# A change to a kernel

A Trainium2 kernel in Tile for eight cores. Each change is traced through the code before it is run; then its result is given, and at the end why.

## The inputs

From the reference program:

~~~python
kernel_name = 'mk_adj_preln_d4_adj_r2_753952'
~~~

The reference program's inputs, by name, type and shape, before any split over the cores:

~~~text
x: bfloat16 [1354, 256]
adj: bfloat16 [1354, 1354]
L0_gnn_Wq: bfloat16 [256, 256]
L0_gnn_bq: bfloat16 [256]
L0_gnn_Wk: bfloat16 [256, 256]
L0_gnn_bk: bfloat16 [256]
L0_gnn_Wv: bfloat16 [256, 256]
L0_gnn_bv: bfloat16 [256]
L1_gnn_W_sa: bfloat16 [256, 256]
L1_gnn_a_sa: bfloat16 [1, 512]
L1_gnn_W_gcnb: bfloat16 [256, 256]
L1_gnn_b_gcnb: bfloat16 [256]
L1_gnn_Wa: bfloat16 [1, 512]
L1_gnn_ba: bfloat16 [1]
L1_gnn_Wb: bfloat16 [1, 512]
L1_gnn_bb: bfloat16 [1]
L2_gnn_W: bfloat16 [256, 256]
L2_gnn_b: bfloat16 [256]
L3_gnn_W: bfloat16 [256, 256]
L3_gnn_U: bfloat16 [256, 256]
~~~

## The kernel

This version passes the check below.

~~~python
import numpy as np
import ml_dtypes
import concourse.bass as bass
from concourse import mybir
BF = mybir.dt.bfloat16
F32 = mybir.dt.float32
AF = mybir.ActivationFunctionType
OP = mybir.AluOpType
AX = mybir.AxisListType
N, D, NC = 1354, 256, 8
Q = 170
NT = (96, 74)
WT = (96, 80)
NCH = (6, 5)
C0 = (0, 6)
C = 11
BIG = 1.0e30
VW = 258
BANKS = ((0, 3), (3, 3), (6, 3), (9, 2))
SBANKS = ((0, 3), (3, 3), (6, 2), (8, 2), (10, 1))
TBANKS = (((0, 5), (5, 5), (10, 1)), ((0, 6), (6, 5)))
ALL = [list(range(NC))]
def input_shard_spec():
    return {}
def _slot_tables():
    pad = np.zeros((128, C), np.float32)
    p = np.arange(128)
    r, a = p // 16, p % 16
    for c in range(5):
        l = 96 + 5 * a + c
        pad[(l >= Q) | (r * Q + l >= N), 6 + c] = -BIG
    own = np.zeros((240, C, Q), np.float32)
    for i in range(Q):
        a_i, c_i = (i // 6, i % 6) if i < 96 else ((i - 96) // 5, 6 + (i - 96) % 5)
        own[112 + a_i, c_i, i] = 1.0
    bf = ml_dtypes.bfloat16
    return pad.astype(bf), own.astype(bf)
def kernel(tc, ins, outs):
    with tc.manual_schedule():
        _body(tc, ins, outs)
def _body(tc, ins, outs):
    nc = tc.nc
    out = outs[0]
    pe, dve, act, pool, sp = nc.tensor, nc.vector, nc.scalar, nc.gpsimd, nc.sync
    pad_np, own_np = _slot_tables()
    pad_d = nc.inline_tensor(pad_np, name="padtab")
    own_d = nc.inline_tensor(own_np, name="owntab")
    pid = sp.partition_id()
    why = "partition_id is 0..7"
    def within(v, lo, hi):
        return nc.s_assert_within(v, lo, hi, skip_runtime_bounds_check_because=why)
    row0 = sp.snap(pid * Q)
    row1 = sp.snap(pid * Q + 96)
    row2 = within(sp.snap(pid * Q + 164 - (pid // 7) * 6), 164, 1348)
    with tc.sbuf_pool(name="sb", bufs=1) as sb, tc.psum_pool(name="ps", bufs=1) as ps:
        def S(shape, dt, name):
            return sb.tile(shape, dt, name=name)
        def bank(name, dt=F32):
            return ps.tile([128, 512 if dt == F32 else 1024], dt, name=name, tag="st", bufs=5)
        def small(name, dt=F32):
            return ps.tile([128, 512 if dt == F32 else 1024], dt, name=name, tag="sm", bufs=3)
        xt = S([96, 2, D], BF, "xt")
        sp.dma_start(out=xt[0:96, 0, :], in_=ins["x"][bass.ds(row0, 96), :])
        sp.dma_start(out=xt[0:68, 1, :], in_=ins["x"][bass.ds(row1, 68), :])
        sp.dma_start(out=xt[68:74, 1, :], in_=ins["x"][bass.ds(row2, 6), :])
        W = {}
        def wtile(nm):
            W[nm] = S([128, 2, D], BF, nm + "_s")
        def loadw(nm, eng):
            if nm not in W:
                wtile(nm)
            eng.dma_start(out=W[nm][:], in_=ins[nm][:, :].rearrange("(k p) f -> p k f", p=128))
        def loadr(nm, n, eng):
            W[nm] = S([1, n], BF, nm + "_s")
            src = ins[nm]
            src = src[:].unsqueeze(0) if len(src.shape) == 1 else src[:, :]
            eng.dma_start(out=W[nm][:], in_=src)
        loadw("L0_gnn_Wq", act)
        loadw("L0_gnn_Wk", act)
        bqc = S([128, 2], BF, "bqc")
        act.dma_start(out=bqc[:], in_=ins["L0_gnn_bq"][:].rearrange("(k p) -> p k", p=128))
        warm_src = S([128, 512], BF, "warm_src")
        dve.memset(warm_src[:], 0.0)
        warm_act = S([1, 2], F32, "warm_act")
        act.activation(warm_act[:, 0:1], warm_src[0:1, 0:1], AF.Exp)
        def warm(n, cols=512):
            w = small("warm")
            for _ in range(n):
                pe.matmul(w[:, 0:cols], warm_src[:, 0:128], warm_src[:, 0:cols], start=True, stop=True)
        loadw("L0_gnn_Wv", act)
        ident = S([128, 128], BF, "ident")
        onesb = S([128, 176], BF, "onesb")
        mhalf = S([128, 2], F32, "mhalf")
        pool.memset(onesb[:], 1.0)
        pool.affine_select(ident[:], onesb[:, 0:128], pattern=[[-1, 128]], compare_op=OP.is_equal,
                           fill=0.0, base=0, channel_multiplier=1)
        pool.memset(mhalf[:], -0.5)
        onesf = S([1, 1], F32, "onesf")
        pool.memset(onesf[:], 1.0)
        ident2 = S([128, 128], BF, "ident2")
        dve.tensor_scalar(ident2[:], ident[:], 2.0, None, OP.mult)
        adjn = S([96, 2, NC * Q], BF, "adjn")
        pool.memset(adjn[:, :, N:NC * Q], 0.0)
        adj = ins["adj"]
        sp.dma_start(out=adjn[0:96, 0, 0:N], in_=adj[bass.ds(row0, 96), :])
        sp.dma_start(out=adjn[0:68, 1, 0:N], in_=adj[bass.ds(row1, 68), :])
        sp.dma_start(out=adjn[68:74, 1, 0:N], in_=adj[bass.ds(row2, 6), :])
        padc = S([128, C], BF, "padc")
        sp.dma_start(out=padc[:], in_=pad_d[:, :])
        loadw("L1_gnn_W_sa", sp)
        loadw("L2_gnn_W", sp)
        bvb = S([96, D], BF, "bvb")
        sp.dma_start(out=bvb[:], in_=ins["L0_gnn_bv"][:].unsqueeze(0).to_broadcast([96, D]))
        wcol = S([128, 3, 4], BF, "wcol")
        loadr("L1_gnn_ba", 1, sp)
        loadr("L1_gnn_bb", 1, sp)
        hn = [S([96, 2, D], BF, f"hn{i}") for i in range(4)]
        yn = S([96, 2, D], BF, "yn")
        ht = {i: S([128, 2, 176], BF, f"ht{i}") for i in (0, 1, 3)}
        gh = [[S([128, NCH[t], VW if i in (0, 3) else D], BF, f"gh{i}{t}") for t in range(2)] for i in range(4)]
        vn = {i: S([96, 2, D], BF, f"vn{i}") for i in (0, 3)}
        gt0 = [S([128, 2, NC, WT[t]], BF, f"gta{t}") for t in range(2)]
        gt3 = [S([128, 2, NC, WT[t]], BF, f"gtd{t}") for t in range(2)]
        go = [S([NT[t], NC, D], BF, f"go{t}") for t in range(2)]
        vn1 = S([96, 2, VW], BF, "vn1")
        gv1 = [S([128, NCH[t], VW], BF, f"gv1{t}") for t in range(2)]
        srn = S([96, 2], F32, "srn")
        gsr = [S([128, NCH[t], 1], F32, f"gsr{t}") for t in range(2)]
        er = S([96, 2], F32, "er")
        rs2 = S([96, 2], F32, "rs2")
        gr2 = [S([128, NCH[t], 1], F32, f"gr2{t}") for t in range(2)]
        dr = S([96, 2], F32, "dr")
        adjb = [S([96, 2, NC, WT[t]], BF, f"adjb{t}") for t in range(2)]
        pool.memset(ht[0][:, :, Q:176], 0.0)
        for t in range(2):
            pool.memset(adjb[1][:, t, :, 74:80], 0.0)
        pool.memset(hn[0][64:96, 1, :], 0.0)
        pool.memset(vn[0][64:96, 1, :], 0.0)
        for t in range(2):
            pool.memset(gh[0][t][:, :, D:VW], 1.0)
        warm(6)
        shared = [g[:, :, 0:D] for gg in gh for g in gg] + [g[:] for g in gt0 + gt3 + go] + [g[:] for g in gv1 + gsr + gr2]
        with tc.collective(replica_groups=ALL, sems=16, shared_outs=shared) as cc:
            sem = list(cc.sems)
            nsem = [0]
            def send(dst, src, pattern, acquire, **sizes):
                s = sem[nsem[0]]
                nsem[0] += 1
                kw = {"sizes": sizes} if sizes else {}
                inc = cc.remote_dma_broadcast_einops(dst, src, remote_sem=s, repeat=pattern, **kw)
                return (s, inc, acquire)
            def send_all(calls):
                s = sem[nsem[0]]
                total, acquires = 0, []
                for f in calls:
                    i0 = nsem[0]
                    _, inc, acq = f()
                    nsem[0] = i0
                    total += inc
                    acquires += acq
                nsem[0] += 1
                return [(s, total, acquires)]
            def arrive(*tokens):
                for s, inc, acquire in tokens:
                    cc.wait_inc(s, inc, acquire=acquire)
            def send_rows(g, h, t):
                w = WT[t]
                return send(g[t][:, :, 0:D], h[0:w, t, :], "R (a c) f -> S (R a) c f", [g[t][:, :, 0:D]], a=16, c=NCH[t])
            def send_t(g, h, t):
                return send(g[t][:], h[:, :, t * 96:t * 96 + WT[t]], "R p k f -> S p k R f", [g[t][:]])
            def key_t(g, k, c):
                t = 0 if c < 6 else 1
                return g[t][:, k].rearrange("p r f -> p (r f)")[:, c - C0[t]::NCH[t]]
            def key_n(g, c):
                t = 0 if c < 6 else 1
                return g[t][:, c - C0[t]]
            ln = {}
            def layernorm(i, src, pre, post, mid=None):
                st, mv, ve, rs, xc = [], [], [], [], []
                ln[i] = (xc, rs)
                for t in range(2):
                    st.append(S([96, 6], F32, f"st{i}{t}"))
                    mv.append(S([96, 2], F32, f"mv{i}{t}"))
                    ve.append(S([96, 1], F32, f"ve{i}{t}"))
                    rs.append(S([96, 1], F32, f"rs{i}{t}"))
                    xc.append(S([96, D], F32, f"xc{i}{t}"))
                def stats(t):
                    dve.bn_stats(st[t][0:NT[t]], src[0:NT[t], t, :])
                def rstd(t):
                    n = NT[t]
                    dve.bn_aggr(mv[t][0:n], st[t][0:n])
                    dve.tensor_scalar(ve[t][0:n], mv[t][0:n, 1:2], 1e-5, None, OP.add)
                    pool.tensor_tensor(rs[t][0:n], ve[t][0:n], mhalf[0:n, 0:1], OP.pow)
                def center(t):
                    n = NT[t]
                    dve.tensor_scalar(xc[t][0:n], src[0:n, t, :], mv[t][0:n, 0:1], 0.0, OP.subtract, OP.max)
                pre(0)
                stats(0)
                rstd(0)
                center(0)
                pre(1)
                stats(1)
                act.mul(hn[i][0:96, 0, :], xc[0][:], rs[0][:])
                send0 = post(0)
                rstd(1)
                if send0:
                    send0()
                center(1)
                if mid:
                    mid()
                dve.tensor_scalar(hn[i][0:74, 1, :], xc[1][0:74], rs[1][0:74], None, OP.mult)
                send1 = post(1)
                if send1:
                    send1()
            def transpose_own(i, t, eng):
                n = NT[t]
                pt = small(f"pt{i}{t}", BF)
                v = pt[:, 0:192].rearrange("p (k f) -> p k f", k=2)
                for k in range(2):
                    pe.transpose(v[:, k, 0:n], hn[i][0:n, t, k * 128:k * 128 + 128], ident[0:n, 0:n])
                dst = ht[i][:, :, t * 96:t * 96 + n]
                if eng is act:
                    act.copy(dst, v[:, :, 0:n])
                else:
                    dve.tensor_copy(dst, v[:, :, 0:n])
            def col_of(row_ap, n, p, off):
                for j in range(n):
                    pe.matmul(p[:, off + j:off + j + 1], row_ap[:, j * 128:(j + 1) * 128], onesb[0:1, 0:1],
                              start=True, stop=True, skip_group_check=True)
            def transpose_w(w, dst, tag, late=False):
                p = small(tag, BF)
                v = p[:, 0:512].rearrange("p (k f) -> p k f", k=2)
                for dk in range(2):
                    for ek in range(2):
                        pe.transpose(v[:, dk, ek * 128:ek * 128 + 128], w[:, ek, dk * 128:dk * 128 + 128], ident[:])
                if late:
                    return lambda: act.copy(dst[:], v)
                act.copy(dst[:], v)
            def matw(lw, rw, dst, scale, tag):
                p = bank(tag)
                v = p[:].rearrange("p (k f) -> p k f", k=2)
                for dk in range(2):
                    for ek in range(2):
                        pe.matmul(v[:, dk, :], lw[:, ek, dk * 128:dk * 128 + 128], rw[:, ek, :],
                                  start=(dk == 0 and ek == 0), stop=(dk == 1 and ek == 1), skip_group_check=True)
                act.mul(dst[:], v, scale)
            def queries(m, hT, t, tag, eng, bias=None):
                n = NT[t]
                p = small(f"{tag}p{t}")
                v = p[:, 0:2 * n].rearrange("p (k f) -> p k f", k=2)
                g = S([128, 2, n], BF, f"{tag}{t}")
                for mk in range(2):
                    for k in range(2):
                        pe.matmul(v[:, mk, :], m[:, k, mk * 128:mk * 128 + 128], hT[:, k, t * 96:t * 96 + n],
                                  start=(mk == 0 and k == 0), stop=(k == 1), skip_group_check=True)
                if bias is None:
                    (act.copy if eng is act else dve.tensor_copy)(g[:], v)
                else:
                    for mk in range(2):
                        if eng is act:
                            act.activation(g[:, mk, :], v[:, mk, :], AF.Identity, bias=bias[:, mk:mk + 1])
                        else:
                            dve.tensor_scalar(g[:, mk, :], v[:, mk, :], bias[:, mk:mk + 1], None, OP.add)
                return g
            def values(i, w, t, p):
                n = NT[t]
                for k in range(2):
                    pe.matmul(p[0:n, t * D:t * D + D], ht[i][:, k, t * 96:t * 96 + n], w[:, k, :],
                              start=(t == 0 and k == 0), stop=(k == 1), skip_group_check=True)
            def values_out(i, t, p, eng):
                n = NT[t]
                (act.copy if eng is act else dve.tensor_copy)(vn[i][0:n, t, :], p[0:n, t * D:t * D + D])
            Wq, Wk = W["L0_gnn_Wq"], W["L0_gnn_Wk"]
            m0 = S([128, 2, D], BF, "m0")
            matw(Wq, Wk, m0, 1.0 / 16.0, "m0p")
            wvT = S([128, 2, D], BF, "wvT")
            c0 = S([128, 2], F32, "c0")
            e_t0, e_h1, e_h2, e_t3 = [], [], [], []
            adjt = S([128, C, Q], BF, "adjt")
            def adj_blocks(t):
                n = NT[t]
                v = adjn[0:n, t, :].rearrange("p (r f) -> p r f", r=NC)
                dve.tensor_copy(adjb[0][0:n, t], v[:, :, 0:96])
                dve.tensor_copy(adjb[1][0:n, t, :, 0:74], v[:, :, 96:Q])
            adjp = [bank(f"adjp{b}", BF) for b in range(4)]
            def adj_tr(b, t):
                c_, nch = BANKS[b]
                n = NT[t]
                for j in range(nch):
                    kt = 0 if c_ + j < 6 else 1
                    src = adjb[kt][0:n, t].rearrange("p r f -> p (r f)")[:, c_ + j - C0[kt]::NCH[kt]]
                    pe.transpose(adjp[b][:, j * Q + t * 96:j * Q + t * 96 + n], src, ident[0:n, 0:n])
            def adj_evac(b, eng):
                c_, nch = BANKS[b]
                d = adjt[:, c_:c_ + nch, :]
                s = adjp[b][:, 0:nch * Q].rearrange("p (c f) -> p c f", f=Q)
                (act.copy if eng is act else dve.tensor_copy)(d, s)
            c0p = small("c0p")
            def post0(t):
                transpose_own(0, t, act)
                if t == 0:
                    wv_out()
                    for m in range(2):
                        for k in range(2):
                            pe.matmul(c0p[:, m:m + 1], Wk[:, k, m * 128:m * 128 + 128], bqc[:, k:k + 1],
                                      start=(m == 0 and k == 0), stop=(m == 1 and k == 1), skip_group_check=True)
                    warm(1)
                else:
                    adj_tr(2, 0)
                    adj_tr(3, 0)
                return lambda: e_t0.append(send_t(gt0, ht[0], t))
            def mid0():
                adj_blocks(0)
                adj_tr(0, 0)
                adj_tr(1, 0)
                warm(1, 256)
            wv_out = transpose_w(W["L0_gnn_Wv"], wvT, "wvp", True)
            warm(2)
            layernorm(0, xt, lambda t: None, post0, mid0)
            adj_blocks(1)
            act.mul(c0[:], c0p[:, 0:2], 1.0 / 16.0)
            adj_tr(0, 1)
            adj_tr(1, 1)
            adj_evac(0, dve)
            adj_evac(1, act)
            g0 = [queries(m0, ht[0], 0, "g0", dve, c0)]
            adj_tr(2, 1)
            adj_tr(3, 1)
            adj_evac(2, dve)
            adj_evac(3, act)
            g0.append(queries(m0, ht[0], 1, "g0", act, c0))
            vp0 = small("vp0")
            for t in range(2):
                values(0, wvT, t, vp0)
            for t in range(2):
                values_out(0, t, vp0, act)
            e_h0 = send_all([lambda t=t: send_rows(gh[0], vn[0], t) for t in range(2)])
            late = ("L1_gnn_W_gcnb", "L3_gnn_W", "L3_gnn_U")
            for nm in late:
                wtile(nm)
                pool.memset(W[nm][:, 0, 0:1], 0.0)
            adjc = S([128, 11, 176], BF, "adjc")
            pool.memset(adjc[:, :, 0:6], 0.0)
            pool.memset(adjc[:, :, 170:176], 1.0)
            pool.memset(adjc[:, 10, :], 0.0)
            ownt = S([128, C, Q], BF, "ownt")
            pool.memset(ownt[:, 0, 0:1], 0.0)
            pool.memset(wcol[:, :, 0:1], 0.0)
            for j, nm in enumerate(("L1_gnn_a_sa", "L1_gnn_Wa", "L1_gnn_Wb")):
                sp.dma_start(out=wcol[:, j, :], in_=ins[nm][:, :].rearrange("o (j p) -> p (o j)", p=128))
            for nm in late:
                loadw(nm, sp)
            loadr("L1_gnn_b_gcnb", D, sp)
            loadr("L2_gnn_b", D, sp)
            sp.dma_start(out=ownt[:], in_=own_d[bass.ds(within(sp.snap(112 - pid * 16), 0, 112), 128), :, :])
            o7 = sp.snap((pid // 7) * 6)
            dst0 = within(sp.snap(6 - o7), 0, 6)
            colv = adj[:, bass.ds(within(sp.snap(row0 - o7), 0, 1184), Q)]
            sp.dma_start(out=adjc[:, 0:10, bass.ds(dst0, Q)],
                         in_=colv[0:1280, :].rearrange("(c p) i -> p c i", p=128))
            sp.dma_start(out=adjc[0:74, 10, bass.ds(dst0, Q)], in_=colv[1280:1354, :])
            for h in (hn[1], hn[2], vn[3]):
                pool.memset(h[64:96, 1, :], 0.0)
            pool.memset(yn[64:96, 1, :], 0.0)
            pool.memset(ht[3][:, :, Q:176], 0.0)
            pool.memset(vn1[64:96, 1, :], 0.0)
            pool.memset(vn1[:, :, D + 1:VW], 0.0)
            pool.memset(srn[:], 0.0)
            pool.memset(rs2[:], 0.0)
            xb = S([96, 2, D], F32, "xb")
            for t in range(2):
                pool.tensor_tensor(xb[0:NT[t], t, :], bvb[0:NT[t], :], xt[0:NT[t], t, :], OP.add)
            def view(tile, t, nch):
                return tile[:, 0:nch * NT[t]].rearrange("p (c f) -> p c f", f=NT[t])
            def open_bank(tag, t, b, lhs, rhs, pads=False):
                c_, nch = TBANKS[t][b]
                n = NT[t]
                st = bank(f"{tag}{t}{b}")
                v = view(st, t, nch)
                pads = pads and c_ + nch > 6
                if pads:
                    pe.matmul(v, ident[:], padc[:, c_:c_ + nch].unsqueeze(2).to_broadcast([128, nch, n]),
                              start=True, stop=False, skip_group_check=True)
                pe.matmul(v, lhs[:], rhs[:, c_:c_ + nch, t * 96:t * 96 + n], start=not pads, stop=False, skip_group_check=True)
                return v
            def softmax(i, s, g, gt):
                pm = [S([128, 2, NT[t]], BF, f"pm{i}{t}") for t in range(2)]
                nm = [S([NT[t], 1], BF, f"nm{i}{t}") for t in range(2)]
                et = [S([128, C, NT[t]], BF, f"et{i}{t}") for t in range(2)]
                def dots(t, b, j0=0, j1=9):
                    c_, nch = TBANKS[t][b]
                    for j in range(j0, min(j1, nch)):
                        for k in range(2):
                            pe.matmul(s[t][b][:, j, :], key_t(gt, k, c_ + j), g[t][:, k, :],
                                      start=False, stop=(j == nch - 1 and k == 1), skip_group_check=True)
                def top(t, b):
                    dve.tensor_reduce(pm[t][:, b, :], s[t][b].rearrange("p c f -> p f c"), AX.X, OP.max)
                def fold():
                    dve.tensor_tensor(pm[0][:, 0, :], s[0][2][:, 0, :], pm[0][:, 0, :], OP.max)
                def flip(t):
                    p = small(f"mt{i}{t}", BF)
                    for b in range(2):
                        pe.transpose(p[0:NT[t], b * 128:b * 128 + 128], pm[t][:, b, :], ident[:])
                    return p
                def neg(t, p):
                    dve.tensor_reduce(nm[t][:], p[0:NT[t], 0:256], AX.X, OP.max, negate=True)
                def sub(t):
                    n = NT[t]
                    for b, (c_, nch) in enumerate(TBANKS[t]):
                        pe.matmul(s[t][b], nm[t][:].to_broadcast([n, 128]),
                                  ident[0:n, 0:n].unsqueeze(1).to_broadcast([n, nch, n]),
                                  start=False, stop=True, skip_group_check=True)
                def exp(t):
                    for b, (c_, nch) in enumerate(TBANKS[t]):
                        act.activation(et[t][:, c_:c_ + nch, :], s[t][b], AF.Exp)
                return et, dots, top, fold, flip, neg, sub, exp
            def rowsum(tag, et, t):
                p = small(tag)
                for c in range(C):
                    pe.matmul(p[0:NT[t], 0:1], et[:, c, :], onesb[:, 0:1], start=(c == 0), stop=(c == C - 1), skip_group_check=True)
                return p
            def gather(p, g, w, chunks, n, q0=0):
                v = p[:, 0:2 * n].rearrange("p (k f) -> p k f", k=2)
                for c in chunks:
                    for k in range(2):
                        pe.matmul(v[:, k, :], key_n(g, c)[:, k * 128:k * 128 + 128], w[:, c, q0:q0 + n],
                                  start=(c == 0 and k == 0), stop=(c == C - 1), skip_group_check=True)
                return v
            def evac(v, n, name, eng):
                u = S([128, 2, n], BF, name)
                (act.copy if eng is act else dve.tensor_copy)(u[:], v)
                return u
            def attend(p, et, g, t, width, chunks=range(C)):
                n = NT[t]
                for c in chunks:
                    pe.matmul(p[0:n, 0:width], et[t][:, c, :], key_n(g, c)[:, 0:width],
                              start=(c == 0), stop=(c == C - 1), skip_group_check=True)
            def attend_t(tag, p, et, g, den, eng):
                n = NT[1]
                v = gather(small(f"{tag}p"), g, et[1], range(C), n)
                dp = rowsum(f"{tag}d", den[1], 1)
                u = evac(v, n, tag, eng)
                for k in range(2):
                    pe.matmul(p[0:n, k * 128:k * 128 + 128], u[:, k, :], ident[:], start=(k == 0), stop=(k == 1), skip_group_check=True)
                return dp[0:n, 0:1]
            def project(p, u, w, t, start=True):
                n = NT[t]
                for k in range(2):
                    pe.matmul(p[0:n, 0:D], u[:, k, :], w[:, k, :], start=(start and k == 0), stop=(k == 1), skip_group_check=True)
            def open0(t, b):
                s0[t][b] = open_bank("s0", t, b, ident2, adjt, True)
            s0 = [[None] * 3, [None] * 2]
            wsT = S([128, 2, D], BF, "wsT")
            whl = S([128, 2, 2], BF, "whl")
            wrb = S([96, D], F32, "wrb")
            at = S([128, C, Q], BF, "at")
            m1 = S([128, C, Q], BF, "m1")
            gb_r = S([1, 2], BF, "gb_r")
            wg = S([128, 4, 3], BF, "wg")
            x1 = S([96, 2, D], F32, "x1")
            rd0 = S([96, 2], F32, "rd0")
            open0(0, 0)
            et0, dots, top, fold, flip, neg, sub, exp = softmax(0, s0, g0, gt0)
            arrive(e_t0[0])
            dots(0, 0)
            top(0, 0)
            open0(0, 2)
            open0(0, 1)
            arrive(e_t0[1])
            dots(0, 2)
            fold()
            dots(0, 1)
            top(0, 1)
            open0(1, 0)
            open0(1, 1)
            dots(1, 0, 0, 3)
            f0 = flip(0)
            neg(0, f0)
            dots(1, 0, 3)
            top(1, 0)
            dots(1, 1)
            top(1, 1)
            sub(0)
            exp(0)
            f1 = flip(1)
            neg(1, f1)
            ws_out = transpose_w(W["L1_gnn_W_sa"], wsT, "wsp", True)
            dve.tensor_scalar(at[:], adjt[:], 0.0, None, OP.not_equal)
            dve.tensor_scalar(m1[:], adjt[:], 0.0, BIG, OP.is_equal, OP.mult)
            o0 = [bank("o00"), None]
            arrive(*e_h0)
            attend(o0[0], et0, gh[0], 0, D + 1, range(0, 3))
            sub(1)
            exp(1)
            ws_out()
            attend(o0[0], et0, gh[0], 0, D + 1, range(3, 6))
            attend(o0[0], et0, gh[0], 0, D + 1, range(6, C))
            o0[1] = bank("o01")
            den0 = [o0[0][0:96, D:D + 1], None]
            u0v = gather(small("u01p"), gh[0], et0[1], range(C), 74)
            u0 = evac(u0v, 74, "u01", act)
            wp = small("wlrp")
            for k in range(2):
                pe.matmul(wp[0:96, 0:D], wcol[:, 0, 2 + k:3 + k].to_broadcast([128, 96]), wsT[:, k, :],
                          start=(k == 0), stop=(k == 1), skip_group_check=True)
            act.mul(wrb[:], wp[0:96, 0:D], -0.99)
            dp0 = rowsum("u01d", et0[1], 1)
            for m in range(2):
                for k in range(2):
                    pe.matmul(dp0[:, 8 + m:9 + m], wsT[:, k, m * 128:m * 128 + 128], wcol[:, 0, k:k + 1],
                              start=False, stop=(k == 1), skip_group_check=True)
            for k in range(2):
                pe.matmul(o0[1][0:74, k * 128:k * 128 + 128], u0[:, k, :], ident[:], start=(k == 0), stop=(k == 1), skip_group_check=True)
            den0[1] = dp0[0:74, 0:1]
            act.mul(whl[:, 0, :], dp0[:, 8:10], 0.99)
            act.copy(gb_r[:, 0:1], W["L1_gnn_ba"][:])
            act.copy(gb_r[:, 1:2], W["L1_gnn_bb"][:])
            act.copy(wg[:, :, 0:2], wcol[:, 1:3, :].rearrange("p w j -> p j w"))
            act.copy(wg[:, 2:4, 2], whl[:, 0, :])
            def pre1(t):
                n = NT[t]
                dve.reciprocal(rd0[0:n, t:t + 1], den0[t])
                if t == 1:
                    dot_r(0)
                dve.scalar_tensor_tensor(x1[0:n, t, :], o0[t][0:n, 0:D], rd0[0:n, t:t + 1], xb[0:n, t, :], OP.mult, OP.add)
            def key_score(t):
                n = NT[t]
                dve.tensor_tensor(srn[0:n, t:t + 1], dr[0:n, t:t + 1], ln[1][1][t][0:n], OP.mult)
            def scaled_values(t):
                n = NT[t]
                act.activation(er[0:96, t:t + 1], srn[0:96, t:t + 1], AF.Exp, scale=1.0 / 99.0)
                p = small(f"vp1{t}")
                for k in range(2):
                    pe.matmul(p[0:n, 0:D], ht[1][:, k, t * 96:t * 96 + n], W["L1_gnn_W_sa"][:, k, :], start=(k == 0), stop=(k == 1))
                act.mul(vn1[0:n, t, 0:D], p[0:n, 0:D], er[0:n, t:t + 1])
            def post1(t):
                if t == 0:
                    dve.scalar_tensor_tensor(whl[:, 1, :], dp0[:, 8:10], 0.99, whl[:, 0, :], OP.mult, OP.subtract)
                    act.copy(cnt[0:1, 0, 0:Q], cnt_p[0:1, 0:Q])
                    e_h1.append(send_rows(gh[1], hn[1], t))
                    transpose_own(1, t, act)
                    open_b()
                    slope(0)
            slb = bank("slb")
            def slope(t):
                n = NT[t]
                for hl in range(2):
                    for k in range(2):
                        pe.matmul(slb[:, t * 96:t * 96 + n], whl[:, hl, k:k + 1].to_broadcast([128, 128]), ht[1][:, k, t * 96:t * 96 + n],
                                  start=(hl == 0 and k == 0), stop=(hl == 1 and k == 1), skip_group_check=True)
            dot_s = S([96, D], F32, "dot_s")
            def dot_r(t):
                n = NT[t]
                dve.scalar_tensor_tensor(dot_s[0:n, :], ln[1][0][t][0:n], 1.0, wrb[0:n, :], OP.mult, OP.mult, accum_out=dr[0:n, t:t + 1])
            cnt_p = small("cntp")
            for c in range(C):
                pe.matmul(cnt_p[0:1, 0:Q], onesb[:, 0:1], at[:, c, :], start=(c == 0), stop=(c == C - 1), skip_group_check=True)
            cnt = S([1, 2, 176], F32, "cnt")
            pool.memset(cnt[:], 1.0)
            b2f = S([1, D], F32, "b2f")
            pool.tensor_copy(b2f[:], W["L2_gnn_b"][:])
            pbb = bank("pb")
            pb = [pbb[:, 0:D], pbb[:, D:2 * D]]
            def open_b():
                for t in range(2):
                    n = NT[t]
                    pe.matmul(pb[t][0:n, :], onesb[0:1, 0:n], W["L1_gnn_b_gcnb"][:, :], start=(t == 0), stop=False, skip_group_check=True)
            e_s = []
            ac = S([128, 11, 176], BF, "ac")
            def ac_part(a, b):
                dve.tensor_scalar(ac[:, a:b, :], adjc[:, a:b, :], 0.0, None, OP.not_equal)
            def mid1():
                key_score(0)
                scaled_values(0)
                dot_r(1)
                key_score(1)
                e_s.extend(send_all([lambda t=t: send(gsr[t][:], srn[0:WT[t], t:t + 1], "R (a c) f -> S (R a) c f", [gsr[t][:]], a=16, c=NCH[t])
                                     for t in range(2)]))
            layernorm(1, x1, pre1, post1, mid1)
            e_h1.append(send_rows(gh[1], hn[1], 1))
            tt_p = bank("ttp")
            arrive(e_h1[0])
            gather(tt_p, gh[1], adjt, range(0, 1), Q)
            ac_part(0, 6)
            transpose_own(1, 1, dve)
            ac_part(6, 11)
            gather(tt_p, gh[1], adjt, range(1, 3), Q)
            slope(1)
            scaled_values(1)
            pool.tensor_copy(vn1[:, :, D], er[:])
            e_v1 = [send(gv1[t][:], vn1[0:WT[t], t, :], "R (a c) f -> S (R a) c f", [gv1[t][:]], a=16, c=NCH[t]) for t in range(2)]
            x1h = S([96, 2, D], F32, "x1h")
            for t in range(2):
                n = NT[t]
                pool.tensor_scalar(x1h[0:n, t, :], x1[0:n, t, :], 0.5, None, OP.add)
            gather(tt_p, gh[1], adjt, range(3, 6), Q)
            arrive(e_h1[1])
            ttv = gather(tt_p, gh[1], adjt, range(6, C), Q)
            wk = S([128, C, Q], F32, "wk")
            et1 = S([128, C, Q], BF, "et1")
            def span(x, t, b):
                c_, nch = TBANKS[t][b]
                return x[t][:, c_:c_ + nch, :]
            arrive(*e_s)
            pa = [bank("pa0"), bank("pa1")]
            def attend1(t, chunks):
                n = NT[t]
                for c in chunks:
                    pe.matmul(pa[t][0:n, 0:D + 1], et1[:, c, t * 96:t * 96 + n], key_n(gv1, c)[:, 0:D + 1],
                              start=(c == 0), stop=(c == C - 1), skip_group_check=True)
            def branch_b(t):
                n = NT[t]
                for k in range(2):
                    pe.matmul(pb[t][0:n, :], tt[:, k, t * 96:t * 96 + n], W["L1_gnn_W_gcnb"][:, k, :],
                              start=False, stop=(k == 1), skip_group_check=True)
            def scores1(b):
                c_, nch = SBANKS[b]
                for c in range(c_, c_ + nch):
                    kt = 0 if c < 6 else 1
                    dve.scalar_tensor_tensor(wk[:, c, :], slb[:, 0:Q], gsr[kt][:, c - C0[kt], :], m1[:, c, :], OP.subtract, OP.max)
            s3 = S([128, C, Q], BF, "s3")
            def s3_bank(b):
                c_, nch = BANKS[b]
                dve.tensor_tensor(s3[:, c_:c_ + nch, :], ownt[:, c_:c_ + nch, :], adjt[:, c_:c_ + nch, :], OP.add)
            def exp1(b):
                c_, nch = SBANKS[b]
                act.activation(et1[:, c_:c_ + nch, :], wk[:, c_:c_ + nch, :], AF.Exp, scale=-1.0)
            def rank_one(t, chunks):
                n = NT[t]
                for c in chunks:
                    for k in range(2):
                        pe.matmul(u1v[:, k, :], key_n(gv1, c)[:, k * 128:k * 128 + 128], et1[:, c, 96:Q],
                                  start=(c == 0 and k == 0), stop=(c == C - 1), skip_group_check=True)
            gth = S([96, 4], F32, "gth")
            el = S([96, 2], F32, "el")
            gate_p = small("gatep")
            u1p = small("u1p")
            u1v = u1p[:, 0:148].rearrange("p (k f) -> p k f", k=2)
            yb = [S([96, D], F32, f"yb{t}") for t in range(2)]
            y1 = S([96, 2, D], F32, "y1")
            th = [S([96, D], F32, f"th{t}") for t in range(2)]
            x2 = S([96, 2, D], F32, "x2")
            ca = S([96, 2], F32, "ca")
            def gates_own(t):
                n = NT[t]
                for k in range(2):
                    pe.matmul(gate_p[0:n, t * 4:t * 4 + 3], ht[1][:, k, t * 96:t * 96 + n], wg[:, 2 + k, :],
                              start=(t == 0 and k == 0), stop=False, skip_group_check=True)
                pe.matmul(gate_p[0:n, t * 4:t * 4 + 2], onesb[0:1, 0:n], gb_r[:], start=False, stop=False, skip_group_check=True)
            def gates_sum(t):
                n = NT[t]
                for k in range(2):
                    pe.matmul(gate_p[0:n, t * 4:t * 4 + 2], tt[:, k, t * 96:t * 96 + n], wg[:, k, 0:2],
                              start=False, stop=(k == 1), skip_group_check=True)
            def y_b(t):
                n = NT[t]
                act.mul(yb[t][0:n, :], pb[t][0:n, :], gth[0:n, 2 * t + 1:2 * t + 2])
            def scale_a(t, den):
                n = NT[t]
                dve.tensor_scalar(ca[0:n, t:t + 1], den, el[0:n, t:t + 1], gth[0:n, 2 * t:2 * t + 1], OP.add, OP.mult)
                dve.reciprocal(ca[0:n, t:t + 1], ca[0:n, t:t + 1])
            def y_a(t):
                n = NT[t]
                dve.scalar_tensor_tensor(y1[0:n, t, :], pa[t][0:n, 0:D], ca[0:n, t:t + 1], yb[t][0:n, :], OP.mult, OP.add)
            def squash(t):
                n = NT[t]
                act.activation(th[t][0:n, :], y1[0:n, t, :], AF.Tanh, scale=0.5)
            scores1(0)
            scores1(1)
            scores1(2)
            for t in range(2):
                gates_own(t)
            exp1(0)
            tt = evac(ttv, Q, "tts", act)
            exp1(1)
            arrive(e_v1[0])
            attend1(0, range(0, 3))
            for t in range(2):
                gates_sum(t)
            branch_b(0)
            attend1(0, range(3, 6))
            exp1(2)
            scores1(3)
            exp1(3)
            scores1(4)
            exp1(4)
            for t in range(2):
                n = NT[t]
                dve.tensor_scalar(gth[0:n, 2 * t:2 * t + 1], gate_p[0:n, 4 * t:4 * t + 1], -60.0, None, OP.max)
            for t in range(2):
                n = NT[t]
                act.activation(gth[0:n, 2 * t + 1:2 * t + 2], gate_p[0:n, 4 * t + 1:4 * t + 2], AF.Tanh, scale=0.5)
                act.activation(el[0:n, t:t + 1], gate_p[0:n, 4 * t + 2:4 * t + 3], AF.Exp, scale=1.0 / 99.0)
                act.activation(gth[0:n, 2 * t:2 * t + 1], gth[0:n, 2 * t:2 * t + 1], AF.Exp, scale=-1.0)
            s3_bank(0)
            for t in range(2):
                n = NT[t]
                dve.tensor_scalar(gth[0:n, 2 * t + 1:2 * t + 2], gth[0:n, 2 * t + 1:2 * t + 2], 0.5, 0.5, OP.mult, OP.add)
                dve.tensor_scalar(el[0:n, t:t + 1], el[0:n, t:t + 1], 1e-5, None, OP.mult)
                dve.tensor_scalar(gth[0:n, 2 * t:2 * t + 1], gth[0:n, 2 * t:2 * t + 1], 1.0, None, OP.add)
            arrive(e_v1[1])
            attend1(0, range(6, 8))
            branch_b(1)
            y_b(0)
            attend1(0, range(8, C))
            rank_one(1, range(0, C))
            den1 = small("den1")
            for c in range(C):
                pe.matmul(den1[0:74, 0:1], et1[:, c, 96:Q], key_n(gv1, c)[:, D:D + 1], start=(c == 0), stop=(c == C - 1), skip_group_check=True)
            scale_a(0, pa[0][0:96, D:D + 1])
            y_a(0)
            y_b(1)
            u1 = evac(u1v, 74, "u1", act)
            squash(0)
            for k in range(2):
                pe.matmul(pa[1][0:74, k * 128:k * 128 + 128], u1[:, k, :], ident[:], start=(k == 0), stop=(k == 1), skip_group_check=True)
            scale_a(1, den1[0:74, 0:1])
            w3T = S([128, 2, D], BF, "w3T")
            warm(1)
            w3_out = transpose_w(W["L3_gnn_W"], w3T, "w3p", True)
            deg4 = small("deg4")
            for t in range(2):
                n = NT[t]
                for c in range(11):
                    pe.matmul(deg4[0:n, t:t + 1], ac[:, c, 6 + t * 96:6 + t * 96 + n], onesb[:, 0:1],
                              start=(t == 0 and c == 0), stop=(c == 10), skip_group_check=True)
            warm(5)
            st2, mv2, ve2 = [[S([96, w], F32, f"{nm}2{t}") for t in range(2)] for nm, w in (("st", 6), ("mv", 2), ("ve", 1))]
            def x2_of(t):
                n = NT[t]
                dve.scalar_tensor_tensor(x2[0:n, t, :], th[t][0:n, :], 0.5, x1h[0:n, t, :], OP.mult, OP.add)
            def stats2(t):
                dve.bn_stats(st2[t][0:NT[t]], x2[0:NT[t], t, :])
            def rows2(t):
                n, w = NT[t], WT[t]
                dve.bn_aggr(mv2[t][0:n], st2[t][0:n])
                dve.tensor_scalar(hn[2][0:n, t, :], x2[0:n, t, :], mv2[t][0:n, 0:1], 0.0, OP.subtract, OP.max)
                dve.tensor_scalar(ve2[t][0:n], mv2[t][0:n, 1:2], 1e-5, None, OP.add)
                def scales():
                    pool.tensor_tensor(rs2[0:n, t:t + 1], ve2[t][0:n], mhalf[0:n, 0:1], OP.pow)
                    return send(gr2[t][:], rs2[0:w, t:t + 1], "R (a c) f -> S (R a) c f", [gr2[t][:]], a=16, c=NCH[t])
                e_h2.extend(send_all([lambda: send_rows(gh[2], hn[2], t), scales]))
            x2_of(0)
            y_a(1)
            squash(1)
            w3_out()
            stats2(0)
            rows2(0)
            x2_of(1)
            stats2(1)
            rows2(1)
            t1T = S([128, 2, D], BF, "t1T")
            matw(W["L3_gnn_U"], w3T, t1T, 1.0, "t1p")
            o2 = [bank("o20"), bank("o21")]
            for t in range(2):
                pe.matmul(o2[t][0:NT[t], 0:D], cnt[0:1, 0, t * 96:t * 96 + NT[t]], b2f[:], start=True, stop=False, skip_group_check=True)
            warm(1, 256)
            rdeg = S([96, 2], F32, "rdeg")
            for t in range(2):
                dve.reciprocal(rdeg[0:NT[t], t:t + 1], deg4[0:NT[t], t:t + 1])
            s3_bank(1)
            u2p = [small("u2p0"), small("u2p1")]
            ats = S([128, C, Q], BF, "ats")
            u2v = [None, None]
            def scale_keys(c, eng):
                r = gr2[0 if c < 6 else 1][:, c - C0[0 if c < 6 else 1], :]
                if eng is act:
                    act.mul(ats[:, c, :], at[:, c, :], r)
                else:
                    dve.tensor_scalar(ats[:, c, :], at[:, c, :], r, None, OP.mult)
            def sum_keys(t, chunks):
                u2v[t] = gather(u2p[t], gh[2], ats, chunks, NT[t], t * 96)
            arrive(e_h2[0])
            for c in range(0, 6):
                scale_keys(c, act if c > 3 else dve)
                for t in range(2):
                    sum_keys(t, range(c, c + 1))
            arrive(e_h2[1])
            for c in range(6, C):
                scale_keys(c, act if c > 8 else dve)
                sum_keys(0, range(c, c + 1))
            sum_keys(1, range(6, C))
            for b in (2, 3):
                s3_bank(b)
            nb3 = S([128, C, Q], BF, "nb3")
            dve.tensor_scalar(nb3[:], s3[:], 0.0, -BIG, OP.is_le, OP.mult)
            u2 = [evac(u2v[0], 96, "u20", act), evac(u2v[1], 74, "u21", act)]
            for t in range(2):
                project(o2[t], u2[t], W["L2_gnn_W"], t, False)
            m3 = S([128, 2, D], BF, "m3")
            matw(t1T, w3T, m3, 1.0, "m3p")
            x3 = S([96, 2, D], F32, "x3")
            def pre3(t):
                n = NT[t]
                dve.scalar_tensor_tensor(x3[0:n, t, :], o2[t][0:n, 0:D], rdeg[0:n, t:t + 1], x2[0:n, t, :], OP.mult, OP.add)
            g3 = []
            def post3(t):
                transpose_own(3, t, act)
                if t == 0:
                    s3b[1].append(open_bank("s3", 1, 1, ident, nb3))
                    warm(1, 256)
                else:
                    warm(2, 256)
                g3.append(queries(m3, ht[3], t, "g3", act if t == 0 else dve))
                if t == 0:
                    warm(1)
                return lambda: e_t3.append(send_t(gt3, ht[3], t))
            s3b = [[open_bank("s3", 0, b, ident, nb3) for b in range(3)], [open_bank("s3", 1, 0, ident, nb3)]]
            warm(3)
            layernorm(3, x3, pre3, post3)
            vp3 = small("vp3")
            for t in range(2):
                values(3, W["L3_gnn_W"], t, vp3)
            for t in range(2):
                values_out(3, t, vp3, act)
            e_h3 = send_all([lambda t=t: send_rows(gh[3], vn[3], t) for t in range(2)])
            et3, dots, top, fold, flip, neg, sub, exp = softmax(3, s3b, g3, gt3)
            arrive(e_t3[0])
            dots(0, 0)
            top(0, 0)
            dots(1, 0)
            top(1, 0)
            arrive(e_t3[1])
            dots(0, 2)
            fold()
            dots(0, 1)
            top(0, 1)
            dots(1, 1)
            warm(1)
            f0 = flip(0)
            top(1, 1)
            neg(0, f0)
            warm(1)
            f1 = flip(1)
            neg(1, f1)
            warm(1)
            sub(0)
            spans = (((0, 2), (2, 3), (5, 2), (7, 3), (10, 1)), ((0, 6), (6, 5)))
            def exps(t):
                for c_, nch in spans[t]:
                    b, off = (0, 0) if c_ < 5 or t == 1 and c_ < 6 else (2, 10) if t == 0 and c_ == 10 else (1, TBANKS[t][1][0])
                    act.activation(et3[t][:, c_:c_ + nch, :], s3b[t][b][:, c_ - off:c_ - off + nch, :], AF.Exp)
            exps(0)
            sub(1)
            warm(1, 256)
            es3 = [[S([128, nch, NT[t]], BF, f"es3{t}{b}") for b, (c_, nch) in enumerate(spans[t])] for t in range(2)]
            def weigh(t, b):
                c_, nch = spans[t][b]
                dve.tensor_tensor(es3[t][b][:], et3[t][:, c_:c_ + nch, :], s3[:, c_:c_ + nch, t * 96:t * 96 + NT[t]], OP.mult)
            arrive(*e_h3)
            rd3 = S([96, 2], F32, "rd3")
            o3 = [bank("o30"), bank("o31"), bank("o32")]
            den3 = small("den3")
            half = (S([128, 3, 96], BF, "half0"), S([128, 5, 74], BF, "half1"))
            def sum3(t, e, start=False, stop=False):
                pe.matmul(den3[0:NT[t], t:t + 1], e, onesb[:, 0:1], start=start, stop=stop, skip_group_check=True)
            def rden3(t):
                dve.reciprocal(rd3[0:NT[t], t:t + 1], den3[0:NT[t], t:t + 1])
            for b, (c_, nch) in enumerate(spans[0]):
                weigh(0, b)
                for c in ((0, 1, 2, 3), (4,), (), (), ())[b]:
                    sum3(0, et3[0][:, c, :], start=(c == 0))
                if b == 4:
                    dve.tensor_tensor(half[0][:], et3[0][:, 5:8, :], et3[0][:, 8:11, :], OP.add)
                for j in range(nch):
                    c = c_ + j
                    if c == 10:
                        for i in range(3):
                            sum3(0, half[0][:, i, :], stop=(i == 2))
                    pe.matmul(o3[0][0:96, 0:D], es3[0][b][:, j, :], key_n(gh[3], c)[:, 0:D],
                              start=(c == 0), stop=(c == C - 1), skip_group_check=True)
            exps(1)
            u3p = [small("u3p0"), small("u3p1")]
            weigh(1, 0)
            weigh(1, 1)
            pool.tensor_tensor(half[1][:], et3[1][:, 0:5, :], et3[1][:, 5:10, :], OP.add)
            rden3(0)
            for k in range(2):
                for b, (c_, nch) in enumerate(spans[1]):
                    for j in range(nch):
                        c = c_ + j
                        pe.matmul(u3p[k][:, 0:74], key_n(gh[3], c)[:, k * 128:k * 128 + 128], es3[1][b][:, j, :],
                                  start=(c == 0), stop=(c == C - 1), skip_group_check=True)
            sum3(1, et3[1][:, 10, :])
            for c in range(5):
                sum3(1, half[1][:, c, :], stop=(c == 4))
            u3 = [S([128, 74], BF, f"u3{k}") for k in range(2)]
            for k in range(2):
                act.copy(u3[k][:], u3p[k][:, 0:74])
            for k in range(2):
                pe.matmul(o3[1 + k][0:74, 0:128], u3[k][:], ident[:], start=True, stop=True)
            dve.scalar_tensor_tensor(yn[0:96, 0, :], o3[0][0:96, 0:D], rd3[0:96, 0:1], x3[0:96, 0, :], OP.mult, OP.add)
            e_y = [send(go[0][:], yn[0:96, 0, :], "R p f -> S p R f", [go[0][:]])]
            rden3(1)
            for k in range(2):
                at_k = slice(k * 128, k * 128 + 128)
                dve.scalar_tensor_tensor(yn[0:74, 1, at_k], o3[1 + k][0:74, 0:128], rd3[0:74, 1:2], x3[0:74, 1, at_k], OP.mult, OP.add)
            e_y.append(send(go[1][:], yn[0:74, 1, :], "R p f -> S p R f", [go[1][:]]))
            lo, hi = 0, 96
            for t in range(2):
                arrive(e_y[t])
                sp.dma_start(out=out[0:1190, :].rearrange("(r l) f -> l r f", l=Q)[lo:hi], in_=go[t][:, 0:7, :])
                last = 96 if t == 0 else 68
                act.dma_start(out=out[1190 + lo:1190 + lo + last, :], in_=go[t][0:last, 7, :])
                lo, hi = 96, Q
~~~

## The check

Each version is built for the chip and then run in the instruction-level simulator with its race detector on. The run must end, and the outputs must be finite and agree with the reference within bounds. A version can fail by a data race, a semaphore race, a deadlock, NaN or inf, wrong values, a read of memory that it has not written, or a refusal by the build. The simulator fills memory that was never written with NaN and refuses most reads of bytes that still belong to an earlier tile. Tile gives a tile its slot at its first write; tiles of one tag take their slots in the order in which the code first writes them, while other ready work may be reordered; a deadlock over slots is found when the kernel is built. The race detector takes semaphore waits and drains, with what follows from them, as order. Queue order serves between TensorE's matmuls and transposes, except in the row-tile case below; on another engine it does not order a compute instruction's write after an earlier compute instruction's read, whatever the distance. It also counts as data races, when nothing orders them, two engines on one PSUM bank and 32-partition quadrant, reads included; two matmuls from different row tiles of one tiling mode into one bank and quadrant; and two Pool instructions in which different Q7 cores both read or both write the same 16 partitions, the cores being counted from each operand's start partition. A wait on an engine's compute instruction covers its earlier compute instructions. Most reads of SBUF or PSUM bytes last written under another tensor's name are refused, padding included.

## Change 1, to the kernel above

~~~diff
--- before.py
+++ after.py
@@ -842,7 +842,6 @@
                     act.activation(et3[t][:, c_:c_ + nch, :], s3b[t][b][:, c_ - off:c_ - off + nch, :], AF.Exp)
             exps(0)
             sub(1)
-            warm(1, 256)
             es3 = [[S([128, nch, NT[t]], BF, f"es3{t}{b}") for b, (c_, nch) in enumerate(spans[t])] for t in range(2)]
             def weigh(t, b):
                 c_, nch = spans[t][b]
@@ -858,13 +857,13 @@
                 dve.reciprocal(rd3[0:NT[t], t:t + 1], den3[0:NT[t], t:t + 1])
             for b, (c_, nch) in enumerate(spans[0]):
                 weigh(0, b)
-                for c in ((0, 1, 2, 3), (4,), (), (), ())[b]:
+                for c in ((0, 1, 2), (3, 4), (), (), ())[b]:
                     sum3(0, et3[0][:, c, :], start=(c == 0))
                 if b == 4:
                     dve.tensor_tensor(half[0][:], et3[0][:, 5:8, :], et3[0][:, 8:11, :], OP.add)
                 for j in range(nch):
                     c = c_ + j
-                    if c == 10:
+                    if c == 9:
                         for i in range(3):
                             sum3(0, half[0][:, i, :], stop=(i == 2))
                     pe.matmul(o3[0][0:96, 0:D], es3[0][b][:, j, :], key_n(gh[3], c)[:, 0:D],
~~~

### Trace

1. The diff in order.
 - Hunk 1 drops `warm(1, 256)` after `sub(1)`: one `small("warm")` tile of PSUM tag "sm" (bufs=3) and one matmul of 256 columns.
 - Hunk 2a moves the `sum3` of chunk 3 from pass b=0 to pass b=1: tuple `((0, 1, 2), (3, 4), (), (), ())`, reading `et3[0]`, writing column 0 of `den3`.
 - Hunk 2b moves the three `sum3` calls on `half[0]` from `c == 10` to `c == 9`: SBUF tile `half0` [128, 3, 96], same `den3` column.

2. Hunk 1, slots. Question: does losing one "sm" tile give a later one a slot still in use? First writes of the tag near here, after: `mt30` (flip(0)), warm, `mt31` (flip(1)), warm, `den3`, `u3p0`, `u3p1`. With three slots, `den3`, `u3p0` and `u3p1` each need one that an earlier tile of the tag, such as `mt30`, `mt31` or a warm tile, has released. The warm tiles have no readers. `mt31` is read by `neg(1, f1)`, whose result `nm[1]` feeds `sub(1)`, issued before any `u3p0` matmul. Nothing that the old holders need lies behind the new tiles, so no cycle forms. No value read anywhere came from the removed matmul; `w` was local to `warm`. The two neighbours on TensorE are now `sub(1)` and the first `sum3`, both with their own dependencies. Hunk 1 closes.

3. Hunk 2a, loop by hand. `spans[0]` is (0,2), (2,3), (5,2), (7,3), (10,1).
 - b=0: `weigh(0, 0)`, then `sum3` for c=0 (start=True), 1, 2. Chunk 2 of `et3[0]` is written by the second activation of `exps(0)`, span (2,3), which the code writes earlier.
 - b=1: `sum3` for 3 and 4, both start=False, both written by that same activation.
 The set 0..4 is complete, each once, with `start=(c == 0)` still on the first. Does another start in the bank fall between? The `o3[0]` matmul with start at c=0 lies in tag "st", another bank. The `sum3(1, ...)` calls into column 1 use start=False and come later. So 2a only makes the PE wait differently.

4. Hunk 2b, loop by hand. Chunk c = c_ + j.
 - b=2: c=5, 6. No `half` use.
 - b=3: c=7, 8, 9. At j=2, c=9, the condition `if c == 9:` holds, and `sum3(0, half[0][:, i, :], stop=(i == 2))` is issued for i=0, 1, 2.
 - b=4: the line `if b == 4:` followed by `dve.tensor_tensor(half[0][:], et3[0][:, 5:8, :], et3[0][:, 8:11, :], OP.add)` comes now, then c=10, with no sum.
 Before the change the single trip with b=4 ran the add first and the c=10 sums after it. Now the three reads stand one pass ahead of the write.

5. Does anything else write `half0` earlier? `half = (S([128, 3, 96], BF, "half0"), S([128, 5, 74], BF, "half1"))` only creates it. No `memset` names it, and the other `half` write is `pool.tensor_tensor(half[1][:], ...)`, on the other tile. The name has bufs=1 and is made once, so there is no earlier generation of it. Could dependency tracking put the add in front? Tracking follows the order in which the code makes accesses; the read precedes, so the later add becomes a write after the read, never its producer. The tile gets its slot at its first write, and at the read it has had none.

6. Consequence. The TensorE matmuls take `half[0][:, i, :]` as stationary operand from bytes never written under that name. Were the bytes merely NaN filled, column 0 of `den3` would go NaN, then `rden3(0)`, then `yn[0:96, 0, :]`. The read itself comes before that.

7. Remaining places: `half[1]` is written by the Pool add before `sum3(1, half[1][:, c, :])`, unchanged. `rden3(0)` still follows all column 0 sums in code order. `weigh` and the `o3[0]` group, with `stop=(c == C - 1)`, are untouched.

8. Weighing. Hunks 1 and 2a are harmless. Hunk 2b reads `half0` before its only write on every schedule, since the order is fixed by the loop. The forecast is a failure as a read of memory that was never written; a NaN report would be the downstream form of the same fault, and wrong finite values are less likely.

Verdict before the run: it reads memory that it has not written, or goes out of bounds (chance of passing: 2 in 100).

### Result

The version read memory that it had not written, or went out of bounds.

~~~text
concourse.bass_interp.WorkerFailure: Worker process crashed during simulation: 1 (exit code 1), 2 (exit code 1), 3 (exit code 1), 4 (exit code 1), 5 (exit code 1), 6 (exit code 1), 7 (exit code 1)
Worker 1 raised RuntimeError: Attempt to read data for sbuf tensor half0_1102 (id: 173) accessed memory that's uninitialized
(The other workers' errors are in this exception's `raised`, and on stderr.)
~~~

## Trying a fix

Steps 4 to 6 found this: sbuf tensor `half0_1102` in worker 1's message is `half[0]`, read at `c == 9` in pass 3 before its only write in pass 4. The add has to come before that read, so its condition moves to `b == 3`; `c == 9` stays.

~~~diff
--- before.py
+++ after.py
@@ -860,5 +860,5 @@
                 for c in ((0, 1, 2), (3, 4), (), (), ())[b]:
                     sum3(0, et3[0][:, c, :], start=(c == 0))
-                if b == 4:
+                if b == 3:
                     dve.tensor_tensor(half[0][:], et3[0][:, 5:8, :], et3[0][:, 8:11, :], OP.add)
                 for j in range(nch):
~~~

Pass 3 now issues the add after `weigh(0, 3)` and before its `j` loop, so the sums at `c == 9` wait for it. Its inputs, chunks 5 to 10 of `et3[0]`, all come from `exps(0)`, earlier in the code. The sum still covers 0 to 4 plus three pairs, eleven chunks, each once. No tile is added. The small remaining risk is a second fault behind the crash, from the dropped warm tile and its shifted `sm` slots. Chance of passing: 95 in 100.

The patched version passed the check.

The run confirms the cause; the patched version was not run on a chip. The patch cures the fault and keeps the change. It also changes the order of other work: on VectorE, `weigh(0, 4)` now stands behind the add, and chunk 9's `o3[0]` matmul behind sums that need chunk 10's exponentials. Returning the sums to `c == 10` would also mend it, at the cost of that hunk. No run tested the dropped `warm(1, 256)` alone.

## Why change 1 failed

Dependencies follow the code's order of accesses, so an add that stands after the reads becomes a write after them and cannot feed them. The rule that refuses most reads of unwritten bytes, these matmuls' among them, comes from the check.

A chip would be harmed too (not run): the code then sums whatever `half0`'s bytes held into column 0 of `den3`, and the `o3[0]` term of `yn[0:96, 0, :]`, to which `x3` is then added, is scaled by the reciprocal that `rden3(0)` takes of that sum.

The trace in hindsight. The forecast was right. Step 4 decided it by running the trips by hand and setting the read against the add; step 5 excluded any other writer. The result bears out step 6: the simulator stopped at the read itself, before any NaN could reach `den3` or `yn`. Step 2's finding that the removed `warm(1, 256)` is harmless agrees with the patched version, which lacks it too and passed. No second fault showed.

To carry over. When a consumer is moved earlier, for instance to an earlier trip of an unrolled loop by changing its condition, run the trips by hand and check that its producer, here guarded by a different loop variable, still comes first in code order.
